# Key projection of the first two head stages merged into one opening pass, with PSUM banks and projection parts per turn rearranged

A Trainium2 kernel in raw Bass, reviewed for correctness before it was run.

## The reference

~~~python
import numpy as np
import jax
import jax.numpy as jnp
def _softmax(x, axis=-1):
    return jax.nn.softmax(x, axis=axis)
def _gelu(x):
    return jax.nn.gelu(x, approximate=True)
def _silu(x):
    return jax.nn.silu(x)
def _sigmoid(x):
    return jax.nn.sigmoid(x)
def _layernorm(x, axis=-1, eps=1e-05):
    m = jnp.mean(x, axis=axis, keepdims=True)
    v = jnp.var(x, axis=axis, keepdims=True)
    return (x - m) / jnp.sqrt(v + eps)
def _scatter_add(tgt, idx, src, axis=0):
    return tgt.at[idx].add(src)
def _segment_sum(src, seg, n):
    return jax.ops.segment_sum(src, seg, n)
kernel_name = 'mk_perceiver_d1_seqx_r2_9c17eb'
def setup_inputs(seed: int=0):
    np.random.seed(seed)
    _w = jnp.asarray
    def _rec_inputs():
        import jax
        import jax.numpy as jnp
        _rk = jax.random.key(seed)
        x = -0.0002928 + 1 * jax.random.normal(jax.random.fold_in(_rk, 1), (4, 128, 512), jnp.float32)
        _lenS = 128 - jax.random.randint(jax.random.fold_in(_rk, 7), (4,), 0, max(1, 128 // 4) + 1, jnp.int32)
        _lenS2 = 2048 - jax.random.randint(jax.random.fold_in(_rk, 8), (4,), 0, max(1, 2048 // 4) + 1, jnp.int32)
        _ctx_1024P = jax.random.normal(jax.random.fold_in(_rk, 11), (4, 16, 512), jnp.float32)
        _ctx_1024c = jax.random.dirichlet(jax.random.fold_in(_rk, 511), 0.3 * jnp.ones((16,), jnp.float32), (4, 2048))
        _ctx_1024t = jnp.einsum('bsk,bkd->bsd', _ctx_1024c, _ctx_1024P)
        _ctx_1024t = _ctx_1024t * jax.lax.rsqrt(jnp.mean(jnp.square(_ctx_1024t)) + 1e-12) * 0.953939
        ctx_1024 = -1.39393e-06 + 0.999914 * (_ctx_1024t + 0.3 * jax.random.normal(jax.random.fold_in(_rk, 611), (4, 2048, 512), jnp.float32))
        fside_1x1xSxS2_0 = 0.000376506 + 0.999991 * jax.random.normal(jax.random.fold_in(_rk, 12), (1, 1, 128, 2048), jnp.float32)
        return (x, ctx_1024, fside_1x1xSxS2_0)
    x, ctx_1024, fside_1x1xSxS2_0 = _rec_inputs()
    def _L0_xattn_setup():
        import jax, jax.numpy as jnp
        import numpy as np
        NUM_HEADS = 16
        KEY_DEPTH = 512
        def _split_heads(x, h):
            b, l, d = x.shape
            return x.reshape(b, l, h, d // h).transpose(0, 2, 1, 3)
        key = jax.random.key(seed)
        ks = jax.random.split(key, 7)
        B, L, D = (2, 1024, 512)
        scale = 1.0 / np.sqrt(D)
        return {'query_antecedent': jax.random.normal(ks[0], (B, L, D), jnp.float32), 'memory_antecedent': jax.random.normal(ks[1], (B, L, D), jnp.float32), 'bias': jax.random.normal(ks[2], (1, 1, L, L), jnp.float32), 'Wq': jax.random.normal(ks[3], (D, KEY_DEPTH), jnp.float32) * scale, 'Wk': jax.random.normal(ks[4], (D, KEY_DEPTH), jnp.float32) * scale, 'Wv': jax.random.normal(ks[5], (D, KEY_DEPTH), jnp.float32) * scale, 'Wo': jax.random.normal(ks[6], (KEY_DEPTH, D), jnp.float32) * scale}
    _L0_xattn_all = _L0_xattn_setup()
    _L0_xattn_in = {k: v for k, v in _L0_xattn_all.items() if k in ('Wq', 'Wk', 'Wv', 'Wo')}
    del _L0_xattn_all
    def _L0_attn_setup():
        import jax, jax.numpy as jnp
        import numpy as np
        EPS = 1e-06
        def rmsnorm(x, w, eps=EPS):
            return x * jax.lax.rsqrt(jnp.mean(x * x, axis=-1, keepdims=True) + eps) * w
        def bitlinear(x, w, eps=EPS):
            xn = x * jax.lax.rsqrt(jnp.mean(x * x, axis=-1, keepdims=True) + eps)
            s = 127.0 / jnp.clip(jnp.max(jnp.abs(xn), axis=-1, keepdims=True), 1e-05, None)
            xq = xn + jax.lax.stop_gradient(jnp.clip(jnp.round(xn * s), -128.0, 127.0) / s - xn)
            ws = 1.0 / jnp.clip(jnp.mean(jnp.abs(w)), 1e-05, None)
            wq = w + jax.lax.stop_gradient(jnp.clip(jnp.round(w * ws), -1.0, 1.0) / ws - w)
            return xq @ wq.T
        def swish(x):
            return x * jax.nn.sigmoid(x)
        def hgrn_scan(i, f):
            B, L, D = i.shape
            def step(h, xf):
                i_t, f_t = xf
                h = f_t * h + i_t
                return (h, h)
            _, o = jax.lax.scan(step, jnp.zeros((B, D), i.dtype), (i.swapaxes(0, 1), f.swapaxes(0, 1)))
            return o.swapaxes(0, 1)
        B, L, H = (4, 2048, 512)
        I = 1408
        key = jax.random.key(seed)
        ks = jax.random.split(key, 12)
        w = lambda k, o, i_: jax.random.normal(k, (o, i_), jnp.float32) * 0.02
        return {'hidden_states': jax.random.normal(ks[0], (B, L, H), jnp.float32), 'lower_bound': jax.random.uniform(ks[1], (H,), jnp.float32), 'attn_norm_w': jnp.ones((H,), jnp.float32), 'w_i': w(ks[2], H, H), 'w_f': w(ks[3], H, H), 'w_g': w(ks[4], H, H), 'g_norm_w': jnp.ones((H,), jnp.float32), 'w_o': w(ks[5], H, H), 'mlp_norm_w': jnp.ones((H,), jnp.float32), 'w_gate': w(ks[6], 2 * I, H), 'w_down': w(ks[7], H, I)}
    _L0_attn_all = _L0_attn_setup()
    _L0_attn_in = {k: v for k, v in _L0_attn_all.items() if k in ('lower_bound', 'attn_norm_w', 'w_i', 'w_f', 'w_g', 'g_norm_w', 'w_o', 'mlp_norm_w', 'w_gate', 'w_down')}
    del _L0_attn_all
    def _L0_ffn_setup():
        import jax, jax.numpy as jnp
        import numpy as np
        TOP_K = 2
        def _moe(x, Wr, br, W1, b1, W2, b2):
            B, S, D = x.shape
            E = Wr.shape[1]
            xt = x.reshape(-1, D)
            logits = xt @ Wr + br
            top_vals, top_idx = jax.lax.top_k(logits, TOP_K)
            mask = jnp.zeros_like(logits, dtype=bool).at[jnp.arange(xt.shape[0])[:, None], top_idx].set(True)
            sparse_logits = jnp.where(mask, logits, -jnp.inf)
            gate = jax.nn.softmax(sparse_logits, axis=-1)
            h = jax.nn.relu(jnp.einsum('td,edh->teh', xt, W1) + b1)
            y = jnp.einsum('teh,ehd->ted', h, W2) + b2
            out = jnp.einsum('ted,te->td', y, gate)
            return out.reshape(B, S, D)
        key = jax.random.key(seed)
        ks = jax.random.split(key, 5)
        B, S, D, E, H = (2, 1024, 512, 8, 2048)
        scale = 1.0 / np.sqrt(D)
        return {'x': jax.random.normal(ks[0], (B, S, D), dtype=jnp.float32), 'Wr': jax.random.normal(ks[1], (D, E), dtype=jnp.float32) * scale, 'br': jnp.zeros((E,), dtype=jnp.float32), 'W1': jax.random.normal(ks[2], (E, D, H), dtype=jnp.float32) * scale, 'b1': jnp.zeros((E, H), dtype=jnp.float32), 'W2': jax.random.normal(ks[3], (E, H, D), dtype=jnp.float32) * (1.0 / np.sqrt(H)), 'b2': jnp.zeros((E, D), dtype=jnp.float32)}
    _L0_ffn_all = _L0_ffn_setup()
    _L0_ffn_in = {k: v for k, v in _L0_ffn_all.items() if k in ('Wr', 'br', 'W1', 'b1', 'W2', 'b2')}
    del _L0_ffn_all
    return {'x': x, 'ctx_1024': ctx_1024, 'fside_1x1xSxS2_0': fside_1x1xSxS2_0, 'L0_xattn_Wq': _L0_xattn_in['Wq'], 'L0_xattn_Wk': _L0_xattn_in['Wk'], 'L0_xattn_Wv': _L0_xattn_in['Wv'], 'L0_xattn_Wo': _L0_xattn_in['Wo'], 'L0_attn_lower_bound': _L0_attn_in['lower_bound'], 'L0_attn_attn_norm_w': _L0_attn_in['attn_norm_w'], 'L0_attn_w_i': _L0_attn_in['w_i'], 'L0_attn_w_f': _L0_attn_in['w_f'], 'L0_attn_w_g': _L0_attn_in['w_g'], 'L0_attn_g_norm_w': _L0_attn_in['g_norm_w'], 'L0_attn_w_o': _L0_attn_in['w_o'], 'L0_attn_mlp_norm_w': _L0_attn_in['mlp_norm_w'], 'L0_attn_w_gate': _L0_attn_in['w_gate'], 'L0_attn_w_down': _L0_attn_in['w_down'], 'L0_ffn_Wr': _L0_ffn_in['Wr'], 'L0_ffn_br': _L0_ffn_in['br'], 'L0_ffn_W1': _L0_ffn_in['W1'], 'L0_ffn_b1': _L0_ffn_in['b1'], 'L0_ffn_W2': _L0_ffn_in['W2'], 'L0_ffn_b2': _L0_ffn_in['b2']}
def reference(x, ctx_1024, fside_1x1xSxS2_0, L0_xattn_Wq, L0_xattn_Wk, L0_xattn_Wv, L0_xattn_Wo, L0_attn_lower_bound, L0_attn_attn_norm_w, L0_attn_w_i, L0_attn_w_f, L0_attn_w_g, L0_attn_g_norm_w, L0_attn_w_o, L0_attn_mlp_norm_w, L0_attn_w_gate, L0_attn_w_down, L0_ffn_Wr, L0_ffn_br, L0_ffn_W1, L0_ffn_b1, L0_ffn_W2, L0_ffn_b2):
    import jax
    import jax.numpy as jnp
    def _L0_xattn_ref(query_antecedent, memory_antecedent, bias, Wq, Wk, Wv, Wo):
        import jax, jax.numpy as jnp
        import numpy as np
        NUM_HEADS = 16
        KEY_DEPTH = 512
        def _split_heads(x, h):
            b, l, d = x.shape
            return x.reshape(b, l, h, d // h).transpose(0, 2, 1, 3)
        h = NUM_HEADS
        d_head = KEY_DEPTH // h
        q = _split_heads(query_antecedent @ Wq, h) * d_head ** (-0.5)
        k = _split_heads(memory_antecedent @ Wk, h)
        v = _split_heads(memory_antecedent @ Wv, h)
        logits = jnp.einsum('bhqd,bhkd->bhqk', q, k) + bias
        weights = jax.nn.softmax(logits, axis=-1)
        x = jnp.einsum('bhqk,bhkd->bhqd', weights, v)
        b, _, l, d = x.shape
        x = x.transpose(0, 2, 1, 3).reshape(b, l, h * d)
        return x @ Wo
    def _L0_attn_ref(hidden_states, lower_bound, attn_norm_w, w_i, w_f, w_g, g_norm_w, w_o, mlp_norm_w, w_gate, w_down):
        import jax, jax.numpy as jnp
        import numpy as np
        EPS = 1e-06
        def rmsnorm(x, w, eps=EPS):
            return x * jax.lax.rsqrt(jnp.mean(x * x, axis=-1, keepdims=True) + eps) * w
        def bitlinear(x, w, eps=EPS):
            xn = x * jax.lax.rsqrt(jnp.mean(x * x, axis=-1, keepdims=True) + eps)
            s = 127.0 / jnp.clip(jnp.max(jnp.abs(xn), axis=-1, keepdims=True), 1e-05, None)
            xq = xn + jax.lax.stop_gradient(jnp.clip(jnp.round(xn * s), -128.0, 127.0) / s - xn)
            ws = 1.0 / jnp.clip(jnp.mean(jnp.abs(w)), 1e-05, None)
            wq = w + jax.lax.stop_gradient(jnp.clip(jnp.round(w * ws), -1.0, 1.0) / ws - w)
            return xq @ wq.T
        def swish(x):
            return x * jax.nn.sigmoid(x)
        def hgrn_scan(i, f):
            B, L, D = i.shape
            def step(h, xf):
                i_t, f_t = xf
                h = f_t * h + i_t
                return (h, h)
            _, o = jax.lax.scan(step, jnp.zeros((B, D), i.dtype), (i.swapaxes(0, 1), f.swapaxes(0, 1)))
            return o.swapaxes(0, 1)
        B, L, H = (4, 2048, 512)
        I = 1408
        residual = hidden_states
        x = rmsnorm(hidden_states, attn_norm_w)
        i = bitlinear(x, w_i)
        f = jax.nn.sigmoid(bitlinear(x, w_f))
        f = lower_bound + (1.0 - lower_bound) * f
        i = swish(i) * (1.0 - f)
        o = hgrn_scan(i, f)
        g = bitlinear(x, w_g)
        o = rmsnorm(o, g_norm_w) * swish(g)
        o = bitlinear(o, w_o)
        residual = o + residual
        h = rmsnorm(residual, mlp_norm_w)
        y = bitlinear(h, w_gate)
        gate, y = jnp.split(y, 2, axis=-1)
        z = bitlinear(swish(gate) * y, w_down)
        return residual + z
    def _L0_ffn_ref(x, Wr, br, W1, b1, W2, b2):
        import jax, jax.numpy as jnp
        import numpy as np
        TOP_K = 2
        def _moe(x, Wr, br, W1, b1, W2, b2):
            B, S, D = x.shape
            E = Wr.shape[1]
            xt = x.reshape(-1, D)
            logits = xt @ Wr + br
            top_vals, top_idx = jax.lax.top_k(logits, TOP_K)
            mask = jnp.zeros_like(logits, dtype=bool).at[jnp.arange(xt.shape[0])[:, None], top_idx].set(True)
            sparse_logits = jnp.where(mask, logits, -jnp.inf)
            gate = jax.nn.softmax(sparse_logits, axis=-1)
            h = jax.nn.relu(jnp.einsum('td,edh->teh', xt, W1) + b1)
            y = jnp.einsum('teh,ehd->ted', h, W2) + b2
            out = jnp.einsum('ted,te->td', y, gate)
            return out.reshape(B, S, D)
        return _moe(x, Wr, br, W1, b1, W2, b2)
    x = x + _L0_xattn_ref(_layernorm(x, axis=-1), ctx_1024, fside_1x1xSxS2_0, L0_xattn_Wq, L0_xattn_Wk, L0_xattn_Wv, L0_xattn_Wo)
    x = x + _L0_attn_ref(_layernorm(x, axis=-1), L0_attn_lower_bound, L0_attn_attn_norm_w, L0_attn_w_i, L0_attn_w_f, L0_attn_w_g, L0_attn_g_norm_w, L0_attn_w_o, L0_attn_mlp_norm_w, L0_attn_w_gate, L0_attn_w_down)
    x = x + _L0_ffn_ref(_layernorm(x, axis=-1), L0_ffn_Wr, L0_ffn_br, L0_ffn_W1, L0_ffn_b1, L0_ffn_W2, L0_ffn_b2)
    return x
_drawn_inputs = setup_inputs
def setup_inputs(seed=0):
    import zlib
    import numpy as np
    out = dict(_drawn_inputs(seed))
    spreads = {'L0_attn_attn_norm_w': (1.0, 0.2),
     'L0_attn_g_norm_w': (1.0, 0.2),
     'L0_attn_mlp_norm_w': (1.0, 0.2),
     'L0_ffn_br': (0.0, 0.1),
     'L0_ffn_b1': (0.0, 0.35),
     'L0_ffn_b2': (0.0, 0.1)}
    factors = {}
    for name, (base, spread) in spreads.items():
        noise = np.random.default_rng([zlib.crc32(name.encode()), seed]).standard_normal(out[name].shape)
        drawn = base * np.exp(spread * noise) if base else spread * noise
        out[name] = jnp.asarray(drawn.astype(out[name].dtype))
    for name, factor in factors.items():
        out[name] = (out[name] * factor).astype(out[name].dtype)
    return out
~~~

## The kernel before

This version passed the check below.

Parts that the change does not touch are left out, as marked.

~~~python
from contextlib import ExitStack
import concourse.bass as bass
from concourse import mybir
F32 = mybir.dt.float32
F32R = mybir.dt.float32r
BF16 = mybir.dt.bfloat16
I32 = mybir.dt.int32
U32 = mybir.dt.uint32
ALU = mybir.AluOpType
ACT = mybir.ActivationFunctionType
AX = mybir.AxisListType
P = 128
B = 4
D = 512
DT = D // P
KEYS = 2048
HEADS = 16
DH = D // HEADS
QUAD = P // DH
QUADS = B * DT
CHUNK = 512
KTILES = KEYS // P
VTILES = CHUNK // P
INNER = 1408
IT = INNER // P
CHUNKS = KEYS // CHUNK
BANK = 512
EXPERTS = 8
HID = 2048
HT = HID // P
STACKS = 4
WIDTHS = (192, 176, 160, 128, 128, 128, 128, 128)
SLOTS = max(WIDTHS)
ROUND_MAGIC = 1.5 * 2.0 ** 23
HIGHEST = 3.0e38
MATS = ("i", "f", "g", "o", "gate", "down")
COLS = {"i": DT * D, "f": DT * D, "g": DT * D, "o": DT * D, "gate": DT * 2 * INNER, "down": IT * D}
FIRST = {mat: sum(COLS[m] for m in MATS[:i]) for i, mat in enumerate(MATS)}
TERN_COLS = sum(COLS.values())
BLOCKS = P // DH
RANGES = P // DH
KK = CHUNK // P
STAGES = QUADS // 2
HALF = D // 2
PARTS_OF_VISIT = 4
PARTS = (4, 4, 4, 4)
VISITS = [("keys", 0, c) for c in range(CHUNKS)]
for h_ in range(STAGES):
    VISITS += [("values", h_, c) for c in reversed(range(CHUNKS))]
    if h_ + 1 < STAGES:
        VISITS += [("keys", h_ + 1, c) for c in range(CHUNKS)]
PIECE = 1024
TERNARY = [(mat, k, 2, 0, D) for mat in MATS[0:4] for k in range(0, DT, 2)]
TERNARY += [("gate", k, 1, lo, min(PIECE, 2 * INNER - lo)) for k in range(DT) for lo in range(0, 2 * INNER, PIECE)]
TERNARY += [("down", k, min(2, IT - k), 0, D) for k in range(0, IT, 2)]
MEAN_AT = (len(TERNARY) + 1) // 2
SCALE_AT = [s for s in range(MEAN_AT + 1, QUADS * BLOCKS)
            if s < 4 * BLOCKS or s // BLOCKS % DT < DT - 1 and s % BLOCKS != 1][:len(TERNARY)]
TOP_AT = (3, 3, 3, 3)
BUFFERS = 3
HIGH_AT = 2
def place_visits():
    chunk = [(h // 2, c) for kind, h, c in VISITS]
    held, used, buffer_of, fresh, freed_by = [None] * BUFFERS, [None] * BUFFERS, [], [], {}
    for i, one in enumerate(chunk):
        if one not in held:
            until = [chunk.index(other, i) if other in chunk[i:] else len(chunk) for other in held]
            at = min(range(BUFFERS), key=lambda n: (-until[n], -1 if used[n] is None else used[n]))
            fresh.append(i)
            freed_by[i] = used[at]
# ... lines 71 to 75 left out
BUFFER_OF, FRESH, FREED_BY = place_visits()
WARMING = 10
class Events:
    def __init__(self, sem, keys, by=1):
        self.sem, self.by, self.turn = sem, by, 0
        self.keys = [key if isinstance(key, tuple) else (key,) for key in keys]
# ... lines 82 to 96 left out
class Ring:
    def __init__(self, banks, first=0):
        self.banks, self.turn, self.of = banks, first, {}
        self.freed = {w: None for w in banks}
    def take(self, use, freed):
        w = self.banks[self.turn % len(self.banks)]
        self.turn += 1
        return w, self.hold(w, use, freed)
    def restart(self):
        self.turn = 0
    def hold(self, w, use, freed):
        before, self.freed[w], self.of[use] = self.freed[w], freed, w
        return before
def perceiver_block(nc, a, out):
    with ExitStack() as life:
        def sb(name, shape, dt, stack=life):
            return stack.enter_context(nc.sbuf_tensor(name, shape, dt))
        def sem(name):
            return life.enter_context(nc.semaphore(name))
        def events(name, keys, by=1):
            return Events(sem(name), list(keys), by)
        psum = life.enter_context(nc.psum_tensor("psum", [P, 8, BANK], F32))
# ... lines 119 to 127 left out
        COLUMNS = 23
# ... lines 129 to 174 left out
        ternary_dram = nc.dram_tensor("ternary_weights", (P, TERN_COLS), BF16, kind="Internal").ap()
        attended = nc.dram_tensor("attended", (D, B * P), F32, kind="Internal").ap()
        rows = lambda w: w.rearrange("(k p) n -> p k n", p=P)
        def kT(h, m):
            return keys_and_values[:, h % 2, 0, m * KEYS:(m + 1) * KEYS]
        def v(h, kb):
            return keys_and_values[:, h % 2, 1, kb * HALF:(kb + 1) * HALF]
        quads, turns = range(QUADS), range(QUADS * BLOCKS)
        LAST_TURN = turns[-1]
# ... lines 184 to 186 left out
        bias_turned = events("bias_turned", ["all"])
        bias_placed = events("bias_placed", [(a_, block) for a_ in range(RANGES) for block in range(BLOCKS)], 16)
        wv_in, wq_in = events("wv_and_down_in", ["all", "down"], 16), events("wq_and_gate_in", ["all", "gate"], 16)
        bias_in = events("bias_in", ["all"], 16)
# ... lines 191 to 194 left out
        ternary_stored = events("ternary_stored", range(len(TERNARY)), 16)
        attended_stored = events("attended_stored", quads[:-1], 16)
        attended_in = events("attended_in", ["wo", "before", "all"], 16)
        ternary_in = events("ternary_in", ["recurrence"], 16)
        parts_split = events("parts_split", [*(("x", t) for t in range(B)), "wq"])
        slice_high = events("slice_high", [*(("wk", k) for k in range(DT)), "wq", "wv"])
        first_ctx_high = events("first_ctx_high", range(DT))
        slice_low = events("slice_low", [*((part, k) for k in range(DT) for part in ("wk", "ctx")),
                                         *(("wv", k) for k in range(DT))])
        ctx_high = events("ctx_high", FRESH[1:])
        ctx_low_v, ctx_low_g = events("ctx_low_v", FRESH[1:CHUNKS]), events("ctx_low_g", FRESH[CHUNKS:])
        key_order = [(h, c, m) for h in range(STAGES) for c in range(CHUNKS) for m in range(2)]
        value_order = [(h, c, pair) for h in range(STAGES) for c in reversed(range(CHUNKS)) for pair in range(2)]
        keys_projected, keys_copied = events("keys_projected", key_order), events("keys_copied", key_order)
        values_projected, values_copied = (events("values_projected", value_order),
                                           events("values_copied", value_order))
        row_measured, row_rooted = (events(name, [(layer, b) for layer in range(3) for b in range(B)])
                                    for name in ("row_measured", "row_rooted"))
        row_normed = events("row_normed", [(layer, b) for layer in (0, 2) for b in range(B)])
        x_turned = events("x_turned", range(B))
        x_copied = events("x_copied", range(B))
        q_projected, q_scaled = events("q_projected", range(DT)), events("q_scaled", range(DT))
        scored, biased = (events(name, [(s, j) for s in turns for j in range(QUAD)]) for name in ("scored", "biased"))
        top_masked, top_spread, least_made, raised, transposed = (
            events(name, turns) for name in ("top_masked", "top_spread", "least_made", "raised", "transposed"))
# ... lines 220 to 224 left out
        wo_done, x1_added = events("wo_done", range(B)), events("x1_added", range(B))
        scores, work = Ring((0, 1, 2, 3)), Ring((4, 5, 6))
        quad_out, sums_out = psum[:, 7, 0:P], psum[:, 7, P:2 * P]
        top_out = psum[:, 7, 2 * P:2 * P + RANGES * QUAD].rearrange("p (a j) -> p a j", a=RANGES)
        mean_out = psum[:, 7, 3 * P:3 * P + len(TERNARY)]
        def ctx_low(i):
            return (ctx_low_v if i < CHUNKS else ctx_low_g).at(i)
        def wait_for_ctx(pe, i):
            if i in FRESH:
                pe.wait_ge(*ctx_low(i))
        def visit_done(i):
            kind, h, c = VISITS[i]
            return (keys_projected if kind == "keys" else values_projected).at(h, c, 1)
        def parts_of(s):
            first = sum(PARTS) * (s // BLOCKS) + sum(PARTS[:s % BLOCKS])
            parts = [divmod(CHUNKS * PARTS_OF_VISIT + p, PARTS_OF_VISIT) for p in range(first, first + PARTS[s % BLOCKS])]
            return [(i, r) for i, r in parts if i < len(VISITS)]
        def highs_after(i, r):
            return [fresh for fresh in FRESH if FREED_BY[fresh] == i - 1 and r == HIGH_AT]
        def quad_weighed_in(s):
            return s // BLOCKS - 1 if s % BLOCKS == 0 and s >= BLOCKS else None
        def piece_place(u):
            mat, k, k_count, lo, count = TERNARY[u % len(TERNARY)]
            return raw_piece[:, u % 2, 0:k_count * count]
        def turned_at(s):
            return min(len(parts_of(s)), TOP_AT[s % BLOCKS])
        def pieces_summed_in(s):
            return [u for u in (2 * s, 2 * s + 1) if 0 <= u < len(TERNARY)]
        def piece_scaled_in(s):
            return SCALE_AT.index(s) if s in SCALE_AT else None
# ... lines 255 to 257 left out
        def tensor_attention(pe):
            def project_keys(h, c, m, ks):
                i = VISITS.index(("keys", h, c))
                if ks[0] == 0:
                    w, free = work.take(("keys", h, c, m), keys_copied.at(h, c, m))
                    if m == 0:
                        wait_for_ctx(pe, i)
# ... lines 265 to 272 left out
                if ks[-1] == DT - 1:
                    mm.then_inc(*keys_projected.made(h, c, m))
            def project_values(h, c, kk):
                i = VISITS.index(("values", h, c))
# ... lines 277 to 286 left out
                for k in range(DT):
                    if (h, c, kk) == (0, CHUNKS - 1, 0):
                        pe.wait_ge(*slice_low.at("wv", k))
                    pe.matmul(place, keys_of(0, k), wv_hi[:, k, columns], start=(k == 0), stop=False)
# ... lines 291 to 293 left out
                    mm.then_inc(*values_projected.made(h, c, pair))
            def project_part(i, r):
                kind, h, c = VISITS[i]
                if kind == "keys":
                    project_keys(h, c, r // 2, range(r % 2 * 2, r % 2 * 2 + 2))
                else:
                    project_values(h, c, r)
            def project_first_keys():
                pe.wait_ge(*constants.at("ident"))
                for _ in range(WARMING):
                    pe.matmul(psum[:, 0, 0:P], ident[:, :], ident[:, :], start=True, stop=True)
                banks = [work.take(("keys", 0, 0, m), keys_copied.at(0, 0, m))[0] for m in range(2)]
                high = lambda k, m: wk_hi[:, k, m * P:(m + 1) * P]
                low = lambda k, m: wk_lo[:, k, m * P:(m + 1) * P]
                for k in range(DT):
                    ch, cl = ctx_part[:, 0, 0, k, :], ctx_part[:, 0, 1, k, :]
                    pe.wait_ge(*slice_high.at("wk", k))
                    pe.wait_ge(*first_ctx_high.at(k))
                    for m, w in enumerate(banks):
                        pe.matmul(psum[:, w, :], high(k, m), ch, start=(k == 0), stop=False)
                    pe.wait_ge(*slice_low.at("wk", k))
                    for m, w in enumerate(banks):
                        pe.matmul(psum[:, w, :], low(k, m), ch, start=False, stop=False)
                    pe.wait_ge(*slice_low.at("ctx", k))
                    for m, w in enumerate(banks):
                        mm = pe.matmul(psum[:, w, :], high(k, m), cl, start=False, stop=(k == DT - 1))
                        if k == DT - 1:
                            mm.then_inc(*keys_projected.made(0, 0, m))
            def turn_x():
                for t in range(B):
                    w, free = work.take(("x", t), parts_split.at("x", t))
                    pe.wait_ge(*row_normed.at(0, t))
                    if free:
                        pe.wait_ge(*free)
                    for k in range(DT):
                        mm = pe.transpose(psum[:, w, k * P:(k + 1) * P], x_in[:, t, k * P:(k + 1) * P], ident[:, :])
                    mm.then_inc(*x_turned.made(t))
            def project_queries():
                pe.wait_ge(*slice_high.at("wq"))
                pe.wait_ge(*x_copied.at(B - 1))
                for g in range(DT):
                    scores.hold(g, ("q", g), q_scaled.at(g))
                    for k in range(DT):
                        pe.matmul(psum[:, g, :], wq_hi[:, k, g * P:(g + 1) * P], xh_hi[:, k, :], start=(k == 0),
                                  stop=False)
                pe.wait_ge(*parts_split.at("x", B - 1))
                for g in range(DT):
                    for k in range(DT):
                        pe.matmul(psum[:, g, :], wq_hi[:, k, g * P:(g + 1) * P], xh_lo[:, k, :], start=False,
                                  stop=False)
                pe.wait_ge(*parts_split.at("wq"))
                for g in range(DT):
                    for k in range(DT):
                        mm = pe.matmul(psum[:, g, :], wq_lo[:, k, g * P:(g + 1) * P], xh_hi[:, k, :], start=False,
                                       stop=(k == DT - 1))
                    mm.then_inc(*q_projected.made(g))
            def score(s):
                n, block = divmod(s, BLOCKS)
                b, g = divmod(n, DT)
                h, m = divmod(n, 2)
                frees = [scores.hold(j, ("score", s, j), biased.at(s, j)) for j in range(QUAD)]
                pe.wait_ge(*frees[-1])
                if block == 0:
                    pe.wait_ge(*keys_copied.at(h, CHUNKS - 1, m))
                tokens_in = slice(b * P + block * DH, b * P + (block + 1) * DH)
                for j in range(QUAD):
# ... lines 360 to 373 left out
            def multiply_quad(n):
                h, m = divmod(n, 2)
                pe.wait_ge(*transposed.at(BLOCKS * n + BLOCKS - 1))
                if m == 0:
                    pe.wait_ge(*values_copied.at(h, 0, 1))
                pe.wait_ge(*least_made.at(min(BLOCKS * n + BLOCKS, LAST_TURN)))
                for kb in range(KTILES):
                    for j in range(QUAD):
# ... lines 382 to 407 left out
            def add_attention_early(b):
                pe.wait_ge(*scores.hold(b, ("wo", b), x1_added.at(b)))
                add_attention(b, b)
            project_first_keys()
# ... lines 412 to 431 left out
        def vector_attention(dve):
# ... lines 433 to 443 left out
                    dve.bn_stats(stats[:, t, :], x_in[:, t, :]).then_inc(*own.made())
                    dve.wait_ge(*own.last())
                    dve.bn_aggr(meanvar[:, t, :], stats[:, t, :]).then_inc(*row_measured.made(0, t))
                for t in range(B):
                    dve.wait_ge(*row_rooted.at(0, t))
                    dve.tensor_scalar(x_in[:, t, :], x_in[:, t, :], meanvar[:, t, 0:1], rstd[:, t:t + 1],
                                      ALU.subtract, ALU.mult).then_inc(*row_normed.made(0, t))
            def split_rows():
                for t in range(B):
                    dve.wait_ge(*x_copied.at(t))
                    columns = slice(t * P, (t + 1) * P)
                    dve.tensor_tensor(xh_lo[:, :, columns],
                                      psum[:, work.of["x", t], :].rearrange("p (k t) -> p k t", k=DT),
                                      xh_hi[:, :, columns].bitcast(F32),
                                      ALU.subtract).then_inc(*parts_split.made("x", t))
            def split_query_weights():
                dve.wait_ge(*slice_high.at("wq"))
                dve.tensor_tensor(wq_lo[:, :, :], wq_sb[:, :, :], wq_hi[:, :, :].bitcast(F32),
                                  ALU.subtract).then_inc(*parts_split.made("wq"))
            def split_value_weights():
                dve.wait_ge(*slice_high.at("wv"))
                for k in range(DT):
                    dve.tensor_tensor(wv_lo[:, k, :], wv_sb[:, k, :], wv_hi[:, k, :].bitcast(F32),
                                      ALU.subtract).then_inc(*slice_low.made("wv", k))
            def add_bias(s, j):
                if (s, j) == (0, 0):
                    dve.wait_ge(*bias_placed.at(RANGES - 1, BLOCKS - 1))
                if s >= 2 and j == 0:
                    dve.wait_ge(*transposed.at(s - 2))
                dve.wait_ge(*scored.at(s, j))
                dve.tensor_tensor_reduce(
                    places_of(s)[:, j, :], psum[:, j, :], biasmap[:, (s % BLOCKS) * BANK:(s % BLOCKS + 1) * BANK], 1.0,
                    HIGHEST, ALU.add, ALU.min, top[:, s % 2, j:j + 1]).then_inc(*biased.made(s, j))
            def transpose_turn(s):
                n, block = divmod(s, BLOCKS)
# ... lines 479 to 483 left out
            def mask_top(s):
                dve.wait_ge(*biased.at(s, QUAD - 1))
                dve.tensor_tensor(masked[:, s % 2, :, :],
                                  top[:, s % 2, :].rearrange("p (o j) -> p o j", o=1).broadcast_to([P, RANGES, QUAD]),
                                  own_range[:, :].rearrange("p (a o) -> p a o", o=1).broadcast_to([P, RANGES, QUAD]),
                                  ALU.mult).then_inc(*top_masked.made(s))
            def join_ranges(s):
                dve.wait_ge(*top_spread.at(s))
                dve.tensor_reduce(shift[:, s % 2, :], top_out.rearrange("p a j -> p j a"), AX.X,
                                  ALU.min).then_inc(*least_made.made(s))
            def invert_sums(n):
                dve.wait_ge(*sums_folded.at(n))
# ... lines 496 to 507 left out
            def find_means():
                dve.wait_ge(*sums_joined.at("all"))
                first = 0
                for mats in (MATS[0:4], MATS[4:5], MATS[5:6]):
# ... lines 512 to 517 left out
                    dve.tensor_scalar(wmean[:, 0, those], wmean[:, 0, those], 1.0 / (P * COLS[mats[0]]), 1e-5,
                                      ALU.mult, ALU.max).then_inc(*own.made())
                    first += count
                dve.wait_ge(*own.last())
                dve.reciprocal(wmean[:, 1, :], wmean[:, 0, :]).then_inc(*mean_ready.made("all"))
                dve.wait_ge(*mean_ready.at("all"))
            def scale_weights(p):
# ... lines 525 to 530 left out
                dve.tensor_scalar(place, place, ROUND_MAGIC - 1.0, ROUND_MAGIC + 1.0, ALU.max,
                                  ALU.min).then_inc(*clipped.made(p))
            def add_attention(b):
                if b == 0:
# ... lines 535 to 573 left out
                if piece_scaled_in(s) is not None:
                    scale_weights(piece_scaled_in(s))
            return transpose_turn, invert_sums, finish, add_attention
        def scalar_attention(act):
            def high_of_ctx(i):
                buffer = BUFFER_OF[i]
                act.wait_ge(*ctx_in[buffer].at(i))
                act.copy(ctx_part[:, buffer, 0, :, :], ctx_raw[:, buffer, 1, :, :]).then_inc(*ctx_high.made(i))
            def copy_keys(h, c, m):
                if h >= 2 and (c, m) == (0, 0):
                    act.wait_ge(*scored.at(BLOCKS * 2 * (h - 1) - 1, QUAD - 1))
                act.wait_ge(*keys_projected.at(h, c, m))
                act.copy(kT(h, m)[:, c * CHUNK:(c + 1) * CHUNK], psum[:, work.of["keys", h, c, m], :]).then_inc(
                    *keys_copied.made(h, c, m))
            def copy_values(h, c, pair):
                if h >= 2 and (c, pair) == (CHUNKS - 1, 0):
                    act.wait_ge(*multiplied.at(2 * (h - 1) - 1))
                act.wait_ge(*values_projected.at(h, c, pair))
                kb = c * KK + 2 * pair
                act.copy(keys_and_values[:, h % 2, 1, kb * HALF:(kb + 2) * HALF],
                         psum[:, work.of["values", h, c, pair], :]).then_inc(*values_copied.made(h, c, pair))
            def copy_unit(i, r):
                kind, h, c = VISITS[i]
                if r % 2:
                    (copy_keys if kind == "keys" else copy_values)(h, c, r // 2)
                for fresh in highs_after(i, r):
                    high_of_ctx(fresh)
            def copy_rows():
                for t in range(B):
                    act.wait_ge(*x_turned.at(t))
                    act.copy(xh_hi[:, :, t * P:(t + 1) * P],
                             psum[:, work.of["x", t], :].rearrange("p (k t) -> p k t", k=DT)).then_inc(
                                 *x_copied.made(t))
            def turn_bias():
                act.wait_ge(*bias_in.at("all"))
                act.activation(bias_ranges[:, :, :].rearrange("p a (k r) -> p a k r", k=KTILES),
                               biasmap[:, :].rearrange("p (k a r) -> p a k r", k=KTILES, a=RANGES), ACT.Copy,
                               scale=-1.0).then_inc(*bias_turned.made("all"))
            def scale_queries():
                for g in range(DT):
                    act.wait_ge(*q_projected.at(g))
                    act.activation(q_all[:, g, :], psum[:, g, :], ACT.Copy,
                                   scale=-float(DH) ** -0.5).then_inc(*q_scaled.made(g))
            def raise_turn(s):
                n, block = divmod(s, BLOCKS)
                act.wait_ge(*least_made.at(s))
                for j in range(QUAD):
                    exp = act.activation(places_of(s)[:, j, :], places_of(s)[:, j, :], ACT.Exp,
                                         bias=shift[:, s % 2, j:j + 1], scale=-1.0,
                                         accum_out=sums[:, n % 2, block, j:j + 1])
                exp.then_inc(*raised.made(s))
            def make_ternary(p):
                mat, k, k_count, lo, count = TERNARY[p]
                act.wait_ge(*clipped.at(p))
                if p:
                    act.wait_ge(*ternary_stored.at(p - 1))
                act.activation(ternary_piece[:, 0:k_count * count], piece_place(len(TERNARY) + p), ACT.Identity,
                               bias=magic[:, 1:2], scale=1.0).then_inc(*made_ternary.made(p))
            for k in range(DT):
                act.wait_ge(*slice_in[k].at("ctx"))
                act.copy(wk_hi[:, k, :], wk_sb[:, k, :]).then_inc(*slice_high.made("wk", k))
            high_of_ctx(1)
            copy_unit(0, 1)
            copy_unit(0, 3)
            copy_rows()
            act.wait_ge(*wq_in.at("all"))
            act.copy(wq_hi[:, :, :], wq_sb[:, :, :]).then_inc(*slice_high.made("wq"))
            high_of_ctx(2)
            for r in range(PARTS_OF_VISIT):
                copy_unit(1, r)
            turn_bias()
            act.wait_ge(*wv_in.at("all"))
            act.copy(wv_hi[:, :, :], wv_sb[:, :, :]).then_inc(*slice_high.made("wv"))
            scale_queries()
            for i in (2, 3):
                for r in range(PARTS_OF_VISIT):
                    copy_unit(i, r)
            for s in turns:
                for i, r in parts_of(s)[:turned_at(s)]:
                    copy_unit(i, r)
                raise_turn(s)
                for i, r in parts_of(s)[turned_at(s):]:
                    copy_unit(i, r)
                if piece_scaled_in(s - 1) is not None:
                    make_ternary(piece_scaled_in(s - 1))
# ... lines 659 to 691 left out
        def sync_attention(sp):
            def load_ctx(i):
# ... lines 694 to 697 left out
                sp.dma_start(ctx_raw[:, buffer, 1, :, :], a["ctx_t"][h // 2].rearrange("(k p) n -> p k n", p=P)
                             [:, :, c * CHUNK:(c + 1) * CHUNK]).then_inc(*ctx_in[buffer].made(i))
            def store_quad(n):
                b, g = divmod(n, DT)
# ... lines 702 to 720 left out
            for k in range(DT):
                sp.dma_start(wk_sb[:, k, :], a["wk"][k * P:(k + 1) * P, :]).then_inc(*slice_in[k].made("wk"))
                sp.dma_start(ctx_raw[:, 0, 1, k, :], a["ctx_t"][0, k * P:(k + 1) * P, 0:CHUNK]).then_inc(
                    *slice_in[k].made("ctx"))
            sp.dma_start(x_in[:, :, :], a["x"].rearrange("b s d -> s b d")).then_inc(*x_loaded.made("first"))
# ... lines 726 to 757 left out
        GATE_AT, STACKED = (16, 8, 0), 24
# ... lines 759 to 801 left out
        GROUPS = ((0, BANK), (BANK, BANK), (2 * BANK, INNER - 2 * BANK))
        SHARED = 1
        FILL = {("state", 1): 4, ("o", 0): 7, ("o_product", 0): 2, ("f", 3): 3, ("g", 2): 3, ("x", 3): 3, ("logits", 3): 2,
                "chosen": 4, "picks": 6}
        z_tiles = tuple(range(k0, min(k0 + QUAD, IT)) for k0 in range(0, IT, QUAD))
        Z_BY_VECTOR = 1
        ROW = D + 4
        PIECES = 8
        PLACES, HIGHS = 13, DT
# ... lines 811 to 819 left out
        xm_dram = nc.dram_tensor("xm_rows", (B * P, ROW), F32, kind="Internal").ap()
# ... lines 821 to 823 left out
        PEAKED = (("a", 0), ("a", 1), ("a", 2), ("o", 0), ("a", 3), ("o", 1), ("m", 0), ("o", 2), ("m", 1), ("o", 3),
                  ("z", 0), ("m", 2), ("z", 1), ("m", 3), ("z", 2), ("z", 3))
        SQUARED = (("a", 0), ("a", 1), ("a", 2), ("state", 0), ("a", 3), ("o", 0), ("state", 1), ("o", 1),
                   ("residual", 0), ("m", 0), ("state", 2), ("o", 2), ("residual", 1), ("m", 1), ("state", 3), ("o", 3),
                   ("residual", 2), ("z", 0), ("m", 2), ("residual", 3), ("z", 1), ("m", 3), ("z", 2), ("z", 3))
        QUANTA = (("a", 0), ("a", 1), ("a", 2), ("o", 0), ("a", 3), ("o", 1), ("m", 0), ("o", 2), ("m", 1), ("o", 3),
                  ("m", 2), ("z", 0), ("z", 1), ("m", 3), ("z", 2), ("z", 3))
        FACTORED = (("a", 0), ("a", 1), ("a", 2), ("o", 0), ("a", 3), ("o", 1), ("m", 0), ("o", 2), ("m", 1), ("o", 3),
                    ("m", 2), ("z", 0), ("z", 1), ("m", 3), ("z", 2), ("z", 3))
        ROUNDED = (("a", 0), ("a", 1), ("a", 2), ("o", 0), ("a", 3), ("o", 1), ("m", 0), ("o", 2), ("m", 1), ("o", 3),
                   ("m", 2), ("z", 0), ("z", 1), ("m", 3), ("z", 2), ("z", 3))
        WHOLE_TURNED = (("a", 0), ("a", 1), ("a", 2), ("o", 0), ("a", 3), ("o", 1), ("m", 0), ("o", 2), ("m", 1),
                        ("o", 3), ("m", 2), ("m", 3))
        WHOLE_COPIED = (("a", 0), ("a", 1), ("a", 2), ("o", 0), ("a", 3), ("o", 1), ("m", 0), ("o", 2), ("m", 1),
                        ("o", 3), ("m", 2), ("m", 3))
        Z_TURNED = ((0, 0), (0, 1), (0, 2), (1, 0), (1, 1), (1, 2), (2, 0), (2, 1), (2, 2), (3, 0), (3, 1), (3, 2))
        Z_COPIED = ((0, 0), (0, 2), (1, 0), (1, 2), (2, 0), (2, 2), (3, 0), (3, 2))
        UP_DONE = ((0, 0), (0, 1), (0, 2), (1, 0), (1, 1), (1, 2), (2, 0), (2, 1), (2, 2), (3, 0), (3, 1), (3, 2))
        UP_SWISHED = ((0, 0), (0, 1), (0, 2), (1, 0), (1, 1), (1, 2), (2, 0), (2, 1), (2, 2), (3, 0), (3, 1), (3, 2))
        UP_GATED = ((0, 0), (0, 2), (1, 0), (1, 2), (2, 0), (2, 2), (3, 0), (3, 2))
# ... lines 844 to 880 left out
        def tensor_recurrence(pe, multiply_quad, fold_sums, add_attention, add_attention_early):
            def take(use, *freed):
                w, free = eight.take(use, freed)
                if free is None:
# ... lines 885 to 958 left out
            def multiply_down(b):
# ... lines 960 to 962 left out
                for k in range(IT):
                    if k % QUAD == 0:
                        pe.wait_ge(*z_copied(b, k // QUAD))
                    mm = pe.matmul(psum[:, w, :], z_intT[:, k, tokens_of(b)], tern["down"][:, k, :], start=(k == 0),
                                   stop=(k == IT - 1))
# ... lines 968 to 1063 left out
        def vector_recurrence(dve, transpose_turn, invert_sums, finish, add_attention):
# ... lines 1065 to 1151 left out
            def best_of(b):
# ... lines 1153 to 1155 left out
                dve.wait_ge(*logits_ready.at(b))
                dve.max(best[:, b, :], logits[:, b, :]).then_inc(*own.made())
                dve.wait_ge(*own.last())
                dve.max_index(best_at[:, b, :], best[:, b, :], logits[:, b, :]).then_inc(*own.made())
# ... lines 1160 to 1255 left out
        def scalar_recurrence(act):
# ... lines 1257 to 1284 left out
            def copy_quantum(b):
                act.wait_ge(*row_turned.at(b))
                act.copy(step_row[:, tokens_of(b)], psum[:, eight.of["row", b], 0:P]).then_inc(*row_copied.made(b))
            def load_silu():
                act.activation(up[:, 0:1], magic[:, 1:2], ACT.Silu).then_inc(*scalar_own.made())
# ... lines 1290 to 1427 left out
        def gpsimd_recurrence(pool):
# ... lines 1429 to 1436 left out
            def quantum(key, b):
# ... lines 1438 to 1444 left out
                pool.wait_ge(*own.last())
                pool.tensor_scalar(step, top_of, rn, 1e-5, ALU.mult, ALU.max).then_inc(*own.made())
                pool.wait_ge(*own.last())
                pool.tensor_scalar(tok[:, i, one], step, wmean[:, 0, mat:mat + 1], None, ALU.mult).then_inc(
# ... lines 1449 to 1670 left out
        IDS = 4
# ... lines 1672 to 1674 left out
        JOBS = [(r, 0, width) for r, width in enumerate(WIDTHS)]
        MAIN = len(JOBS)
# ... lines 1677 to 1694 left out
        HALVES_OF = [(j, s) for j in range(DT) for s in range(2)]
# ... lines 1696 to 1717 left out
        TURN_AT, ID_AT = 2, 1
        FIRST_IDS, GATES_AT, B2_AT, SECOND_IDS = 2, 3, (4, 5), 7
        LATER_HALVES = {4: (2, 0), 6: (2, 1), 8: (3, 0), 10: (3, 1)}
# ... lines 1721 to 1734 left out
        def tensor_experts(pe):
# ... lines 1736 to 1852 left out
            def product_b2(b):
# ... lines 1854 to 1860 left out
                mm.then_inc(*routed_t.made("b2", b))
            def jobs(first, end):
                if first:
                    find_rows(first)
# ... lines 1865 to 1892 left out
        def vector_experts(dve):
# ... lines 1894 to 1917 left out
            flat_place, flat_in = (rows[:, :, :].rearrange("p b e -> p (b e)") for rows in (place, place_in))
            def place_by_rank(lo, end):
                n = end - lo
                dve.tensor_tensor(place_at[:, :, lo:end, :],
# ... lines 1922 to 1934 left out
            dve.wait_ge(own.sem, own.count - 1)
            dve.max(ranked[:, :], keys_e[:, :]).then_inc(*own.made())
            dve.wait_ge(own.sem, own.count - 1)
            dve.tensor_tensor(flat_in, psum[:, 1, 0:B * EXPERTS], flat_place, ALU.subtract).then_inc(*own.made())
# ... lines 1939 to 2002 left out
            def hidden_tile(q, h):
                r, _, width = JOBS[q]
                dve.wait_ge(*hidden_done.at(q, h))
                dve.tensor_scalar(hidden[:, h, 0:width], psum[:, hidden_banks.of["hidden", q, h], 0:width],
                                  b1[:, r, h:h + 1], 0.0, ALU.add, ALU.max).then_inc(*hidden_v.made(q, h))
            def low_weights(q, j, s):
                dve.wait_ge(*high_made.at(q, j, s))
# ... lines 2010 to 2030 left out
            def add_b2(b):
                dve.wait_ge(*routed_t.at("b2", b))
                dve.tensor_tensor(x1[:, b, :], psum[:, b2_banks[b].of["b2", b], :], x1[:, b, :],
                                  ALU.add).then_inc(*routed_v.made("out", b))
            def jobs(first, end):
                for q in range(first, end):
                    if q == first and q:
# ... lines 2038 to 2082 left out
            parts = [gate_stack[:, :, at:at + EXPERTS] for at in GATE_AT]
            dve.tensor_copy(parts[0], gate[:, :, :]).then_inc(*own.made())
            dve.tensor_copy(parts[2], gate[:, :, :])
            dve.wait_ge(*own.last())
# ... lines 2087 to 2089 left out
            dve.wait_ge(*own.last())
            dve.tensor_reduce(load[:, :], over[:, :], AX.X, ALU.max).then_inc(*routed_v.made("load"))
            dve.wait_ge(*routed_v.at("b1"))
            jobs(0, MAIN)
# ... lines 2094 to 2100 left out
        def scalar_experts(act):
# ... lines 2102 to 2104 left out
            def copy_gates():
                act.wait_ge(*routed_t.at("gatesT"))
                act.copy(gateT[:, :], psum[0:STACKED, spare_banks.of["gatesT"], :]).then_inc(
                    *routed_a.made("gatesT"))
            def copy_picked():
# ... lines 2110 to 2125 left out
            def high_weights(q, j, s):
                at = place_of(q, DT + j)
                if s == 0:
                    act.wait_ge(*arrived(q, DT + j))
                    if q - 1 in narrows:
                        act.wait_ge(*(w2_used.at(q - 1, j) if j < DT - 1 else y_done.at(q - 1, 0)))
                act.copy(w_high[j][:, rows_of(s), :], wring[at][:, rows_of(s), :]).then_inc(*high_made.made(q, j, s))
            def high_hidden(q, g):
                width = JOBS[q][2]
# ... lines 2135 to 2138 left out
            def copy_yT(q, k):
                act.wait_ge(*y_done.at(q, k))
                act.copy(yT[:, k, 0:JOBS[q][2]], y_place(q, k)).then_inc(*yT_a.made(q, k))
            def gate_output(q):
                count = tiles_of(q)[0][1]
# ... lines 2144 to 2152 left out
                act.activation(y_rows[0:count, q % 2, 0, :], psum[0:count, w, :], ACT.Copy,
                               scale=slot_gate[0:count, q % 2, 0, 2:3]).then_inc(*y_ready_a.made(q))
            def jobs(first, end):
                for q in range(first, end):
                    if q == first and q:
# ... lines 2158 to 2190 left out
        def gpsimd_experts(pool):
# ... lines 2192 to 2203 left out
            def scatter(q):
# ... lines 2205 to 2211 left out
                for st, count in tiles_of(q):
                    pool.indirect_dma_start(
                        out_rows, bass.IndirectOffsetOnAxis(ap=row_id[0:count, q % IDS, st:st + 1], axis=0),
                        y_rows[0:count, q % 2, st, :], None, bounds_check=B * P - 1,
                        compute_op=ALU.add).then_inc(*scattered.made(q, st))
            def jobs(first, end):
                gather(first)
                for q in range(first, end):
# ... lines 2220 to 2223 left out
                scatter(end - 1)
                pool.wait_ge(*scattered.at(end - 1, last_tile(end - 1)))
            pool.wait_ge(*rows_out.at("meta"))
            jobs(0, MAIN)
# ... lines 2228 to 2313 left out
def kernel(**inputs):
# ... lines 2315 to 2318 left out
    args = {name[3:]: nc.dram_tensor(name, t.shape, mybir.dt.from_np(t.dtype), kind="ExternalInput").ap()
            for name, t in arrays.items()}
    out = nc.dram_tensor("out_x", (B, P, D), F32, kind="ExternalOutput").ap()
# ... lines 2322 to 2324 left out
~~~

## The change

Stages 0 and 1 both read the first context chunk of batch 0, so the opening pass now projects that chunk's keys for both stages while it is resident, and the separate visit for stage 1 is dropped. The fourth product borrows bank 0 of the scores ring, and the transposes of x move to banks 1, 2, 3 and 0 so that the work ring stays with keys and values. With one visit fewer, turns 53 to 59 carry three projection parts instead of four, which lightens those turns, and turn 60 carries the last three. Event order, bank lookup and the scalar engine's copies follow the new order.

~~~diff
--- before.py
+++ after.py
@@ -42,14 +42,14 @@
 KK = CHUNK // P
 STAGES = QUADS // 2
 HALF = D // 2
 PARTS_OF_VISIT = 4
-PARTS = (4, 4, 4, 4)
+FULL_TURNS, FULL_PARTS, LATE_PARTS = 53, 4, 3
 VISITS = [("keys", 0, c) for c in range(CHUNKS)]
 for h_ in range(STAGES):
     VISITS += [("values", h_, c) for c in reversed(range(CHUNKS))]
     if h_ + 1 < STAGES:
-        VISITS += [("keys", h_ + 1, c) for c in range(CHUNKS)]
+        VISITS += [("keys", h_ + 1, c) for c in range(CHUNKS) if (h_, c) != (0, 0)]
 PIECE = 1024
 TERNARY = [(mat, k, 2, 0, D) for mat in MATS[0:4] for k in range(0, DT, 2)]
 TERNARY += [("gate", k, 1, lo, min(PIECE, 2 * INNER - lo)) for k in range(DT) for lo in range(0, 2 * INNER, PIECE)]
 TERNARY += [("down", k, min(2, IT - k), 0, D) for k in range(0, IT, 2)]
@@ -203,8 +203,11 @@
                                          *(("wv", k) for k in range(DT))])
         ctx_high = events("ctx_high", FRESH[1:])
         ctx_low_v, ctx_low_g = events("ctx_low_v", FRESH[1:CHUNKS]), events("ctx_low_g", FRESH[CHUNKS:])
         key_order = [(h, c, m) for h in range(STAGES) for c in range(CHUNKS) for m in range(2)]
+        key_order.remove((1, 0, 0))
+        key_order.remove((1, 0, 1))
+        key_order[2:2] = [(1, 0, 0), (1, 0, 1)]
         value_order = [(h, c, pair) for h in range(STAGES) for c in reversed(range(CHUNKS)) for pair in range(2)]
         keys_projected, keys_copied = events("keys_projected", key_order), events("keys_copied", key_order)
         values_projected, values_copied = (events("values_projected", value_order),
                                            events("values_copied", value_order))
@@ -235,11 +238,14 @@
         def visit_done(i):
             kind, h, c = VISITS[i]
             return (keys_projected if kind == "keys" else values_projected).at(h, c, 1)
         def parts_of(s):
-            first = sum(PARTS) * (s // BLOCKS) + sum(PARTS[:s % BLOCKS])
-            parts = [divmod(CHUNKS * PARTS_OF_VISIT + p, PARTS_OF_VISIT) for p in range(first, first + PARTS[s % BLOCKS])]
+            first, end = (FULL_PARTS * min(t, FULL_TURNS) + LATE_PARTS * max(0, t - FULL_TURNS) for t in (s, s + 1))
+            parts = [divmod(CHUNKS * PARTS_OF_VISIT + p, PARTS_OF_VISIT) for p in range(first, end)]
             return [(i, r) for i, r in parts if i < len(VISITS)]
+        def key_bank(h, c, m):
+            use = ("keys", h, c, m)
+            return work.of[use] if use in work.of else scores.of[use]
         def highs_after(i, r):
             return [fresh for fresh in FRESH if FREED_BY[fresh] == i - 1 and r == HIGH_AT]
         def quad_weighed_in(s):
             return s // BLOCKS - 1 if s % BLOCKS == 0 and s >= BLOCKS else None
@@ -302,8 +308,10 @@
                 pe.wait_ge(*constants.at("ident"))
                 for _ in range(WARMING):
                     pe.matmul(psum[:, 0, 0:P], ident[:, :], ident[:, :], start=True, stop=True)
                 banks = [work.take(("keys", 0, 0, m), keys_copied.at(0, 0, m))[0] for m in range(2)]
+                banks += [work.take(("keys", 1, 0, 0), keys_copied.at(1, 0, 0))[0], 0]
+                scores.hold(0, ("keys", 1, 0, 1), keys_copied.at(1, 0, 1))
                 high = lambda k, m: wk_hi[:, k, m * P:(m + 1) * P]
                 low = lambda k, m: wk_lo[:, k, m * P:(m + 1) * P]
                 for k in range(DT):
                     ch, cl = ctx_part[:, 0, 0, k, :], ctx_part[:, 0, 1, k, :]
@@ -317,27 +325,27 @@
                     pe.wait_ge(*slice_low.at("ctx", k))
                     for m, w in enumerate(banks):
                         mm = pe.matmul(psum[:, w, :], high(k, m), cl, start=False, stop=(k == DT - 1))
                         if k == DT - 1:
-                            mm.then_inc(*keys_projected.made(0, 0, m))
+                            mm.then_inc(*keys_projected.made(m // 2, 0, m % 2))
             def turn_x():
                 for t in range(B):
-                    w, free = work.take(("x", t), parts_split.at("x", t))
+                    w = (t + 1) % QUAD
+                    free = scores.hold(w, ("x", t), parts_split.at("x", t))
                     pe.wait_ge(*row_normed.at(0, t))
                     if free:
                         pe.wait_ge(*free)
                     for k in range(DT):
                         mm = pe.transpose(psum[:, w, k * P:(k + 1) * P], x_in[:, t, k * P:(k + 1) * P], ident[:, :])
                     mm.then_inc(*x_turned.made(t))
             def project_queries():
                 pe.wait_ge(*slice_high.at("wq"))
-                pe.wait_ge(*x_copied.at(B - 1))
+                pe.wait_ge(*parts_split.at("x", B - 1))
                 for g in range(DT):
                     scores.hold(g, ("q", g), q_scaled.at(g))
                     for k in range(DT):
                         pe.matmul(psum[:, g, :], wq_hi[:, k, g * P:(g + 1) * P], xh_hi[:, k, :], start=(k == 0),
                                   stop=False)
-                pe.wait_ge(*parts_split.at("x", B - 1))
                 for g in range(DT):
                     for k in range(DT):
                         pe.matmul(psum[:, g, :], wq_hi[:, k, g * P:(g + 1) * P], xh_lo[:, k, :], start=False,
                                   stop=False)
@@ -452,9 +460,9 @@
                 for t in range(B):
                     dve.wait_ge(*x_copied.at(t))
                     columns = slice(t * P, (t + 1) * P)
                     dve.tensor_tensor(xh_lo[:, :, columns],
-                                      psum[:, work.of["x", t], :].rearrange("p (k t) -> p k t", k=DT),
+                                      psum[:, scores.of["x", t], :].rearrange("p (k t) -> p k t", k=DT),
                                       xh_hi[:, :, columns].bitcast(F32),
                                       ALU.subtract).then_inc(*parts_split.made("x", t))
             def split_query_weights():
                 dve.wait_ge(*slice_high.at("wq"))
@@ -582,9 +590,9 @@
             def copy_keys(h, c, m):
                 if h >= 2 and (c, m) == (0, 0):
                     act.wait_ge(*scored.at(BLOCKS * 2 * (h - 1) - 1, QUAD - 1))
                 act.wait_ge(*keys_projected.at(h, c, m))
-                act.copy(kT(h, m)[:, c * CHUNK:(c + 1) * CHUNK], psum[:, work.of["keys", h, c, m], :]).then_inc(
+                act.copy(kT(h, m)[:, c * CHUNK:(c + 1) * CHUNK], psum[:, key_bank(h, c, m), :]).then_inc(
                     *keys_copied.made(h, c, m))
             def copy_values(h, c, pair):
                 if h >= 2 and (c, pair) == (CHUNKS - 1, 0):
                     act.wait_ge(*multiplied.at(2 * (h - 1) - 1))
@@ -601,9 +609,9 @@
             def copy_rows():
                 for t in range(B):
                     act.wait_ge(*x_turned.at(t))
                     act.copy(xh_hi[:, :, t * P:(t + 1) * P],
-                             psum[:, work.of["x", t], :].rearrange("p (k t) -> p k t", k=DT)).then_inc(
+                             psum[:, scores.of["x", t], :].rearrange("p (k t) -> p k t", k=DT)).then_inc(
                                  *x_copied.made(t))
             def turn_bias():
                 act.wait_ge(*bias_in.at("all"))
                 act.activation(bias_ranges[:, :, :].rearrange("p a (k r) -> p a k r", k=KTILES),
@@ -632,10 +640,11 @@
             for k in range(DT):
                 act.wait_ge(*slice_in[k].at("ctx"))
                 act.copy(wk_hi[:, k, :], wk_sb[:, k, :]).then_inc(*slice_high.made("wk", k))
             high_of_ctx(1)
-            copy_unit(0, 1)
-            copy_unit(0, 3)
+            for h in range(2):
+                for m in range(2):
+                    copy_keys(h, 0, m)
             copy_rows()
             act.wait_ge(*wq_in.at("all"))
             act.copy(wq_hi[:, :, :], wq_sb[:, :, :]).then_inc(*slice_high.made("wq"))
             high_of_ctx(2)
~~~

## The check

The check is the build for the chip, then a run in the instruction-level simulator with its race detector on. The run must end, and the outputs must be finite and agree with the reference within bounds. The ways it can end:

A. it passes
B. a data race: two accesses to the same memory (SBUF, PSUM or DRAM) that nothing orders, a PSUM bank conflict among them
C. a semaphore race: a wait that different increments can meet, or an increment or clear that is not ordered with a wait and can change what the wait sees
D. deadlock or hang: instructions wait on each other for ever, whether the build finds the cycle, the simulator stops, or the run times out
E. NaN or inf turns up in an output or on the way
F. wrong values: finite, but they differ from the reference by more than the check allows
G. a read of memory that was never written or still holds another tile's data, or an access out of bounds
H. the build refuses the kernel: no space, an operand or instruction that the hardware rules do not allow, or a check of the builder such as low-precision accumulation
I. the chip stops the program with an error

## The review, before the run

**Event order.** `key_order` becomes (0,0,0), (0,0,1), (1,0,0), (1,0,1), (0,1,0), and so on. `keys_projected.made(m // 2, 0, m % 2)` and the `copy_keys(h, 0, m)` loops follow that order. Weight columns `m * P` for m = 2, 3 belong to stage 1. Safe.

**PSUM banks.**
- The opening pass uses 4, 5, 6 and 0. The warm-up matmuls on bank 0 are on the same engine and come earlier.
- The transposes use banks 1, 2, 3 and 0. Only t = 3 meets an earlier holder, and it gets `keys_copied.at(1, 0, 1)` from `scores.hold` and waits on it.
- `project_queries` now waits for `parts_split.at("x", B - 1)` before its first write. That covers the DVE reads, and through `dve.wait_ge(*x_copied.at(t))` also the scalar reads and the writes of `xh_hi`.
- The next work takes get 4, 5 and 6 back, freed by the copies of (0,0,0), (0,0,1) and (1,0,0).
- `key_bank` finds (1,0,1) in `scores.of`. Safe.

**Part counts.** There are 63 visits, so 59 × 4 = 236 parts follow the opening four. Turns 0..52 take 212, and turns 53..60 take 24, which is exact. Keys of stage 7 finish in turn 55, before stage 7 begins at 56.

Values of stage 7 finish with the third part of turn 60, the turn in which quad 14 is weighed. `multiply_quad(14)` waits for `values_copied.at(7, 0, 1)` and also for `least_made.at(60)`. `turned_at(60)` is 3, so all three parts should precede the spreading of the top. The PE loop is not shown. The fit is tight but appears free of a cycle.

**Keys and values buffers.** Stage 1 writes buffer 1 early, and no earlier stage uses it. Later stages keep the `scored` and `multiplied` guards. An overlay of that region in the omitted allocations cannot be excluded.

**Context buffers.** Rerunning the placement gives FRESH = 0, 1, 2, 3, 7, 10, 14, 15, and so on. `FREED_BY[3]` is 0, so chunk 3 goes into buffer 0, which the opening pass reads.
- The high half is safe. `highs_after(1, 2)` puts `high_of_ctx(3)` after the copy of (0,1,0), which waits for `keys_projected` to reach 5, past all four opening groups.
- The raw load is different. `load_ctx` writes `ctx_raw[:, buffer, 1, :, :]`. The fixed slot 1, and the fact that low parts sit in `ctx_part[:, buffer, 1]`, indicate one memory where raw becomes low in place.
- Its guard, in omitted lines, should be `visit_done(FREED_BY[i])`. For visit 0 that is still `keys_projected.at(0, 0, 1)`, a count of 2.

**The doubtful place, in numbers.** At k = 3 the last loop issues four matmuls `high(k, m), cl`, with `cl = ctx_part[:, 0, 1, 3, :]`. They raise `keys_projected` to 1, 2, 3 and 4.

The old pass ended at 2, so 2 meant that the buffer was free. Now 2 arrives with two matmuls still to read `cl`. The SP queue may then start the load of chunk 3 over those bytes.

Nothing visible on SP appears to wait for a later event. The load cannot sit behind `bias_turned`, because `turn_bias` follows `high_of_ctx(3)` on the scalar engine. In-order matmuls do not help, since the increment belongs to the second and the reads to the third and fourth. DMA latency may hide the overlap in time, but it is not an order. The guard would have to be `keys_projected.at(1, 0, 1)`, a count of 4.

**Numerics.** The new keys use the same three-product split as before. The values should be unchanged if the order holds.

The least trust goes to `visit_done(0)` as the guard on the reload of context buffer 0.

A 0.13, B 0.75, C 0.01, D 0.05, E 0.005, F 0.02, G 0.01, H 0.02, I 0.005

Forecast: B

## The result

The version failed with a data race.

~~~text
RaceCondition: Single-core race (core 0)
WRITE(ctx_raw) without proper synchronization with prior op READ(ctx_part) which is PE instruction #58, but this WRITE is only synchronized with PE instructions through #56. The current op is SDMA packets on HWDGE queue of SP (qSPDynamicHW) engines 0,1,2,3,4,5,6,7,8,9,10,11,12,13,14,15 (#14 on engine 0).
Prior Instruction I-126 :  PE Matmult out=[dt.float32@psum_set:[[4096, 128], [1, 512]]] in=[dt.float32r@ctx_part_set+3584:[[12288, 128], [1, 512]], dt.float32r@wk_hi_set+1920:[[2048, 128], [1, 128]]] start_tensor_calc=False stop_tensor_calc=True tile_size=(128, 128) tile_position=(0, 0)  update:S[keys_projected]++1
Current Instruction I-17668 :  SP DMACopy wait:S[keys_projected]>=2 out=[dt.float32@ctx_raw_set+2048:[[12288, 128], [512, 4], [1, 512]]] in=[dt.float32@in_ctx_t_set+1536:[[2048, 128], [262144, 4], [1, 512]]] queue=qSPDynamicHW mode=Copy oob_is_err=True cce_op=AluOpType.bypass single_packet=False ant_dge_precooked=True  update:S[ctx0_in]+=16
~~~

## The repair

A later version passed the same check. Against the failing version:

~~~diff
--- before.py
+++ after.py
@@ -230,19 +230,19 @@
         quad_out, sums_out = psum[:, 7, 0:P], psum[:, 7, P:2 * P]
         top_out = psum[:, 7, 2 * P:2 * P + RANGES * QUAD].rearrange("p (a j) -> p a j", a=RANGES)
         mean_out = psum[:, 7, 3 * P:3 * P + len(TERNARY)]
         def ctx_low(i):
             return (ctx_low_v if i < CHUNKS else ctx_low_g).at(i)
         def wait_for_ctx(pe, i):
             if i in FRESH:
                 pe.wait_ge(*ctx_low(i))
         def visit_done(i):
-            kind, h, c = VISITS[i]
+            kind, h, c = VISITS[i] if i else ("keys", 1, 0)
             return (keys_projected if kind == "keys" else values_projected).at(h, c, 1)
         def parts_of(s):
             first, end = (FULL_PARTS * min(t, FULL_TURNS) + LATE_PARTS * max(0, t - FULL_TURNS) for t in (s, s + 1))
             parts = [divmod(CHUNKS * PARTS_OF_VISIT + p, PARTS_OF_VISIT) for p in range(first, end)]
             return [(i, r) for i, r in parts if i < len(VISITS)]
         def key_bank(h, c, m):
             use = ("keys", h, c, m)
             return work.of[use] if use in work.of else scores.of[use]
         def highs_after(i, r):
~~~

## Why

The opening pass was widened but the event that stands for "visit 0 is done" was left where it was.

`banks` now holds four entries instead of two, so each of the three inner loops issues four matmuls. The last loop, `mm = pe.matmul(psum[:, w, :], high(k, m), cl, start=False, stop=(k == DT - 1))`, reads `cl`, which is `ctx_part[:, 0, 1, k, :]`. At k = 3 each matmul also raises `keys_projected` through `.made(m // 2, 0, m % 2)`. The order is (0,0,0), (0,0,1), (1,0,0), (1,0,1), counts 1 to 4.

`visit_done(0)` still takes `VISITS[0]`, which is `("keys", 0, 0)`. It returns `keys_projected.at(0, 0, 1)`, a count of 2. Before the change, count 2 was on the last matmul of the pass. Now two readers of `cl` come after it.

The tool's numbers fit.
- The pass issues 10 warm-up matmuls and 4 × 12 products, 58 in all. The last loop at k = 3 is #55 to #58, so count 2 is on #56. This is the message's "only synchronized with PE instructions through #56".
- The reader at `ctx_part_set+3584` is buffer 0, low part, k = 3: 2048 + 3 × 512. Its weights at `wk_hi_set+1920` are k = 3, m = 3: 1536 + 3 × 128. Its output is bank 0. This is the fourth product, #58.
- The writer is the SP load with `wait:S[keys_projected]>=2`. It goes to `ctx_raw_set+2048`, which is buffer 0, slot 1, all four k. Its source offset 1536 is chunk 3 of batch 0.

The report also shows that `ctx_raw` and `ctx_part` share bytes, since it sets a write of one against a read of the other. By the same count #57 is uncovered as well, though the tool names only #58.

The repair changes one line: `kind, h, c = VISITS[i] if i else ("keys", 1, 0)`. For visit 0 the guard becomes `keys_projected.at(1, 0, 1)`, a count of 4, which is the increment on #58. PE matmuls complete in order, so that increment follows every read of buffer 0 in the pass.

This cures the fault, because the load now waits for its last reader. It adds no cycle: by the printed code, count 4 needs the identity constant, the opening chunk and the weights, and the pass takes its banks without waiting. The repaired version also ran to its end.

Nothing else of the change was touched, and the repaired version passed. The bank moves, `key_bank`, the new `key_order`, the turn counts and the scalar copies therefore needed no repair.

The lines that place visits in buffers and issue the load are partly left out. That the load of chunk 3 takes its wait from `visit_done` is inferred from the printed wait and from the repair's effect. How often the bytes would really be overwritten is not settled.

## On a chip

The fault is real on a chip too: no wait shown or reported holds the load back after count 2, so chunk 3's raw data could replace the low part while the last two matmuls read it, which would give finite but wrong stage 1 keys for chunk 0. It may seldom show, since the Trainium skill ("DMA: Bandwidth & Descriptors") gives about 0.6 µs to the first byte on this DMA path, and the two matmuls follow #56 directly. This rests on the code and that page; no chip run is shown.

## The review in hindsight

The review was right, and in the detail the tool later printed. The deciding step was to ask what count 2 meant before and after: "The old pass ended at 2, so 2 meant that the buffer was free. Now 2 arrives with two matmuls still to read `cl`." It named the buffer, the incoming chunk, the kept wait and the guard that the repair adopted, `keys_projected.at(1, 0, 1)`.

It also separated two ways in which buffer 0 is overwritten. The scalar engine's high part is covered by a wait for count 5, while the raw load is covered only by count 2. Stopping at the first would have closed the suspicion wrongly.

Two links were inferences: that `ctx_raw` and `ctx_part` share memory, and that the load waits on `visit_done(FREED_BY[i])`. Both were marked as such, and the tool message bears out the shared bytes and the count of 2. No real flaw stands out.

## What to carry to other kernels

When one pass takes over the work of another, find every event that stood for "the input is no longer needed" and check that it still sits on the last reader. A count that used to end a loop may now fall in its middle, although neither the wait nor the count has changed. In-order execution on the reading engine does not help: an increment covers at most its own instruction and earlier ones, never those after it. Check each writer of a reused buffer separately, since one may be well guarded and another not.
